# A change to a kernel

A Trainium2 kernel in raw Bass. Each change is traced through the code before it is run; then its result is given, and at the end why.

## The inputs

From the reference program:

~~~python
kernel_name = 'mk_adaln_ffn_d1_seqx_r8_f2ea4c'
~~~

The reference program's inputs, by name, type and shape:

~~~text
x: float32 [32, 32, 256]
itok_B_0_6: int32 [32]
L0_cond_W: float32 [256, 256]
L0_cond_A: float32 [8, 16, 256]
L0_cond_Bm: float32 [8, 256, 16]
L0_cond_scalings: float32 [8]
L0_ffn_w_gate: float32 [8, 256]
L0_ffn_w1: float32 [8, 704, 256]
L0_ffn_w2: float32 [8, 256, 704]
L0_ffn_w3: float32 [8, 704, 256]
~~~

## The kernel

This version passes the check below. Parts that the changes do not touch are left out, as marked.

~~~python
from contextlib import ExitStack
import concourse.bass as bass
from concourse import mybir
P = 128
TOKENS = 1024
DIM = 256
KC = DIM // P
HALF = 512
HALVES = TOKENS // HALF
BATCH, SEQ = 32, 32
ADAPTERS, RANK = 8, 16
EXPERTS = 8
HIDDEN = 704
FULL = HIDDEN // P
TAIL = HIDDEN - FULL * P
TILES = TOKENS // P
PAIRS = EXPERTS // 2
TOP = 2
ITEM_COLS = 2 * KC * P
TAILS_AT = FULL * ITEM_COLS
DOWN_AT = TAILS_AT + KC * 2 * TAIL
W_COLS = DOWN_AT + FULL * DIM
STACK_AT = W_COLS
HI_COLS = W_COLS + DIM
SLOT_COLS = HI_COLS + W_COLS
RING = 4
RING_SHIFT = 2
PIECES = [slice(0, 2 * ITEM_COLS), slice(2 * ITEM_COLS, DOWN_AT), slice(DOWN_AT, W_COLS)]
RAW_LOADS = [16, 16, 48]
PK_A = 0
PK_W = PK_A + KC * P
# ... lines 32 to 38 stand in the diff
WIDTH = [4 * P, 4 * P, 3 * P]
UNITS = [2 * P, 2 * P, P + TAIL]
CHOICES = TOP * TILES
SELECTED = 1
# ... lines 43 to 54 stand in the diff
            0.0031588352285325527, 1.2130615711212158, 310.5437927246094, 39749.59375]
KEY_OFFSET = 8.0 * (1 - LUT_MIN / 2)
ROUND_SIGNED = 1.5 * 2.0 ** 23
ROUND_POSITIVE = 2.0 ** 23
# ... lines 59 to 65 left out
U32 = mybir.dt.uint32
AX_X = mybir.AxisListType.X
# ... lines 68 to 73 stand in the diff
        def ps(name):
            return ctx.enter_context(nc.psum_tensor(name, [P, HALF], F32))
        def sem(name):
            return ctx.enter_context(nc.semaphore(name))
        zeros = sb("zeros", [P, P], F32R)
        ident = sb("ident", [P, P])
        before = sb("before", [P, P], F16)
        ones = sb("ones", [P, P], F16)
        iota_r = sb("iota_r", [P, P, CHOICES], U16)
        iota_s = sb("iota_s", [P, SLOTS + 1, CHOICES], U16)
        token_id = sb("token_id", [P, CHOICES], F16)
        spare_row = sb("spare_row", [P, SLOTS + 1])
# ... lines 86 to 89 left out
        rs = sb("rs", [P, 4, TILES])
# ... lines 91 to 97 left out
        ends_i = sb("ends_i", [P, EXPERTS], I32)
# ... lines 99 to 110 left out
        src_i = sb("src_i", [P, SLOTS + 1], U32)
        dst_a = sb("dst_a", [P, SLOTS + 1])
        dst_b = sb("dst_b", [P, SLOTS + 1])
# ... lines 114 to 119 stand in the diff
        adapter_f = sb("adapter_f", [P, 1])
        adapter_mask = sb("adapter_mask", [P, BATCH])
        rows = sb("rows", [P, SLOTS, DIM])
# ... lines 123 to 128 left out
        tail_hi = [sb(f"tail_hi{i}", [P, DIM], F32R) for i in range(2)]
        raw = sb("raw", [P, HI_COLS])
        stage = rows[:, SLOTS - HI_COLS // DIM:, :].rearrange("p s d -> p (s d)")
        with ExitStack() as early:
            def sb_early(name, shape, dt=F32):
                return early.enter_context(nc.sbuf_tensor(name, shape, dt))
# ... lines 135 to 138 left out
            pk_hi = sb_early("pk_hi", [P, PK_G], F32R)
            pk_lo = sb_early("pk_lo", [P, PK_G], F32R)
# ... lines 141 to 155 stand in the diff
        xt = ps("xt")
# ... lines 157 to 162 stand in the diff
        zeros_ready = sem("zeros_ready")
        consts_ready = sem("consts_ready")
# ... lines 165 to 168 left out
        xa_done = sem("xa_done")
# ... lines 170 to 177 stand in the diff
        logits_made = sem("logits_made")
# ... lines 179 to 188 left out
        src_ready = sem("src_ready")
        dst_done = sem("dst_done")
        dst_ready = sem("dst_ready")
        slots_ready = sem("slots_ready")
# ... lines 193 to 198 stand in the diff
        whi_step = sem("whi_step")
        ring_free = sem("ring_free")
# ... lines 201 to 203 left out
        xs_lo_ready = sem("xs_lo_ready")
        gu_done = sem("gu_done")
        silu_done = sem("silu_done")
        hid_done = sem("hid_done")
        ht_done = sem("ht_done")
        h_hi_ready = sem("h_hi_ready")
        h_lo_ready = sem("h_lo_ready")
        down_done = sem("down_done")
        y_out = sem("y_out")
        scattered = sem("scattered")
        x_back_in = sem("x_back_in")
        y_in = [sem(f"y_in{i}") for i in range(TILES // 2)]
# ... lines 216 to 222 stand in the diff
            return slice(h * HALF, (h + 1) * HALF)
        def as_f32(ap):
            return ap.bitcast(F32)
        def ring_at(e):
            return ((e + RING_SHIFT) % RING) * SLOT_COLS
        def hi_part(e, cols):
            return w_all[:, ring_at(e) + cols.start:ring_at(e) + cols.stop]
        def lo_part(e, cols):
            return w_all[:, ring_at(e) + HI_COLS + cols.start:ring_at(e) + HI_COLS + cols.stop]
        def stack_part(e, half):
# ... lines 233 to 243 stand in the diff
        c_bank = [gu[t // 2][:, (t % 2) * DIM:(t % 2 + 1) * DIM] for t in range(TILES)]
# ... lines 245 to 248 left out
        src_at, occ_at, second_at = 128, 256, 256 + SLOTS + 1
        block = ctx.enter_context(nc.Block())
        @block.sync
        def _(sp):
            for kc in range(KC):
# ... lines 254 to 283 stand in the diff
            nc.gpsimd.memset(as_f32(g_both[:, :, :]), 0.0).then_inc(zeros_ready, 1)
            nc.gpsimd.memset(ident[:, :], 0.0).then_inc(pool_step, 1)
            nc.gpsimd.memset(before[:, :], 1.0).then_inc(pool_step, 1)
            nc.gpsimd.memset(lower[:, :, :], float(P)).then_inc(pool_step, 1)
            nc.gpsimd.iota(adapter_i[:, :], [[0, 1]], base=0, channel_multiplier=1)
            pool.wait_ge(pool_step, 3)
# ... lines 290 to 312 left out
            def gather(s):
                nc.gpsimd.indirect_dma_start(
                    out=rows[:, s, :], out_offset=None, in_=c_dram[:, :],
                    in_offset=bass.IndirectOffsetOnAxis(ap=src_i[:, s:s + 1], axis=0)).then_inc(rows_in[s], 16)
            def low(e, k):
# ... lines 318 to 361 stand in the diff
                    nc.gpsimd.tensor_copy(hi_part(e, cols), raw[:, cols]).then_inc(whi_step, 1)
                    pool.wait_ge(whi_step, steps)
# ... lines 364 to 397 stand in the diff
                if e >= 2:
                    act.wait_ge(w_ready, e - 1)
                copy(tail_hi[e % 2][:, :], raw_tail(e)).then_inc(whi_ready, 1)
            def c_copy(b):
                act.wait_ge(c_done, b + 1)
                copy(c_rows[:, 2 * b:2 * b + 2, :].rearrange("p t d -> p (t d)"), gu[b][:, :]).then_inc(c_out, 1)
                act.wait_ge(c_out, b + 1)
# ... lines 405 to 407 left out
            copy(pk_hi[:, 0:PK_W], pack[:, 0:PK_W]).then_inc(pk_hi_ready, 1)
# ... lines 409 to 418 stand in the diff
            copy(xa_hi[0][:, :], xa[0][:, :]).then_inc(xa_hi_ready, 1)
            act.wait_ge(g_done, 1)
            act.wait_ge(zeros_ready, 2)
# ... lines 422 to 428 stand in the diff
                copy(logits[:, tok_of(h)], logits_at[h]).then_inc(logits_out, 1)
# ... lines 430 to 439 left out
            expert_tail_hi(1)
# ... lines 441 to 448 stand in the diff
                                         bank[:, :].rearrange("p (a k b) -> p a k b", k=2, b=P)[:, :, 0, :],
                                         ACT.Silu).then_inc(silu_done, 1)
                else:
                    nc.scalar.activation(sg[i % 2][:, 0:P], bank[:, 0:P], ACT.Silu)
                    nc.scalar.activation(sg[i % 2][:, P:P + TAIL], bank[:, 2 * P:2 * P + TAIL],
# ... lines 454 to 467 stand in the diff
                if i < ITEMS:
                    silu(i)
                if j == 1 and s + 1 < SLOTS:
# ... lines 471 to 485 stand in the diff
            def chain(ins):
                steps[0] += 1
                ins.then_inc(dve_step, 1)
                dve.wait_ge(dve_step, steps[0])
            def beside(ins):
                steps[0] += 1
                ins.then_inc(dve_step, 1)
# ... lines 493 to 532 left out
            def full(i):
                return rt[:, i, :]
            def by_tile(ap):
                return ap.rearrange("p (t e) -> p t e", e=EXPERTS)
# ... lines 537 to 555 left out
                                    ALU.is_ge).then_inc(picked_ready, 1)
# ... lines 557 to 564 stand in the diff
            chain(nc.vector.tensor_scalar(filled[:, :], filled[:, :], ROUND_POSITIVE, ROUND_POSITIVE,
# ... lines 566 to 597 left out
            nc.vector.tensor_copy(src_i[:, :], xt[:, src_at:src_at + SLOTS + 1]).then_inc(src_ready, 1)
            chain(nc.vector.tensor_scalar(slot_f[:, :], slot_f[:, :], 1.0, float(EXPERTS), ALU.add, ALU.min))
            chain(nc.vector.tensor_tensor(slot_w[:, :], slot_f[:, :], digits[:, :], ALU.mult))
# ... lines 601 to 613 stand in the diff
                return nc.vector.tensor_tensor(lo_part(e, cols), raw[:, cols], as_f32(hi_part(e, cols)), ALU.subtract)
            def expert_tail_lo(e):
                dve.wait_ge(whi_ready, 4 * e + 4)
                nc.vector.tensor_tensor(stack_part(e, 1), raw_tail(e, LOWER), as_f32(tail_hi[e % 2][LOWER, :]),
# ... lines 618 to 627 stand in the diff
                                        as_f32(xs_hi[s % 2][:, :]), ALU.subtract).then_inc(xs_lo_ready, 1)
# ... lines 629 to 636 stand in the diff
                                            bank[:, :].rearrange("p (a k b) -> p a k b", k=2, b=P)[:, :, 1, :],
                                            sg[i % 2][:, :].rearrange("p (a b) -> p a b", b=P),
                                            ALU.mult).then_inc(hid_done, 1)
                else:
                    nc.vector.tensor_tensor(hid[i % HBUFS][:, 0:P], bank[:, P:2 * P], sg[i % 2][:, 0:P], ALU.mult)
                    nc.vector.tensor_tensor(
# ... lines 643 to 645 left out
                        ALU.mult).then_inc(hid_done, 1)
            def hidden_lo(i):
                dve.wait_ge(h_hi_ready, i + 1)
# ... lines 649 to 662 stand in the diff
                                              full(poly).unsqueeze(1).broadcast_to([P, TOP, TILES * EXPERTS]),
# ... lines 664 to 671 left out
                chain(nc.vector.reciprocal(rs[:, total, :], weight_sum[:, :]))
# ... lines 673 to 679 stand in the diff
                if i < ITEMS:
# ... lines 681 to 683 left out
                if 1 <= i <= ITEMS:
# ... lines 685 to 706 stand in the diff
# ... lines 707 to 712 left out
            def adapters(h):
# ... lines 714 to 723 left out
                for kc in range(KC):
                    pe.wait_ge(x_lo_ready, kc + 1 if h == 0 else KC + 1)
# ... lines 726 to 749 stand in the diff
                last.then_inc(g_done, 1)
            def base(t):
# ... lines 752 to 773 left out
            def turn_logits(h):
                pe.wait_ge(logits_out, h + 1)
                for t in range(h * TILES // HALVES, (h + 1) * TILES // HALVES):
                    last = nc.tensor.transpose(turned_logits[:, 2 * EXPERTS * t:2 * EXPERTS * (t + 1)],
# ... lines 778 to 784 stand in the diff
# ... lines 785 to 824 left out
            last.then_inc(dst_done, 1)
            pe.wait_ge(c_out, TILES // 2)
            for _ in range(KEEP_WARM):
# ... lines 828 to 835 stand in the diff
            def moving(at, offset, count):
                cols = w_all[:, bass.ds(at + offset, count * 2 * P)]
                return cols.rearrange("p (a b) -> p a b", b=2 * P)[:, :, 0:P]
            def gate_up(i, at):
                s, j = step_of(i)
                if j == 0:
# ... lines 842 to 849 stand in the diff
                stay_hi, stay_lo = xs_hi[s % 2], xs_lo[s % 2]
                for kc in range(KC):
# ... lines 852 to 857 stand in the diff
                    last = nc.tensor.matmul(out, stay_lo[:, kc * P:(kc + 1) * P], moving(at, first + kc * P, n),
                                            start=False, stop=kc == KC - 1)
# ... lines 860 to 867 stand in the diff
                last.then_inc(ht_done, 1)
            def down(i, at):
                s, j = step_of(i)
                pe.wait_ge(h_lo_ready, i + 1)
                if i == 0:
                    pe.wait_ge(dst_ready, 1)
                elif j == 0:
                    pe.wait_ge(y_out, s)
                out = ya[:, 0:DIM]
                for q in range(2):
                    stay_hi = h_hi[i % HBUFS][:, q * P:(q + 1) * P]
                    stay_lo = h_lo[i % HBUFS][:, q * P:(q + 1) * P]
                    if j == 2 and q == 1:
                        w_stack = w_all[:, bass.ds(at + STACK_AT, DIM)]
                        nc.tensor.matmul(out, stay_hi, w_stack, start=False, stop=False)
                        last = nc.tensor.matmul(out, stay_lo, w_stack, start=False, stop=True)
                    else:
                        cols = DOWN_AT + (2 * j + q) * DIM
                        w_h = w_all[:, bass.ds(at + cols, DIM)]
                        w_l = w_all[:, bass.ds(at + HI_COLS + cols, DIM)]
                        nc.tensor.matmul(out, stay_hi, w_l, start=j == q == 0, stop=False)
                        nc.tensor.matmul(out, stay_hi, w_h, start=False, stop=False)
                        last = nc.tensor.matmul(out, stay_lo, w_h, start=False, stop=False)
                last.then_inc(down_done, 1)
            def load_words():
# ... lines 893 to 933 stand in the diff
    from concourse.bass_utils import run_bass_kernel_spmd
    def chunked(a):
        return a.reshape(KC, P, *a.shape[1:]).swapaxes(0, 1)
    x = np.asarray(inputs["x"]).reshape(TOKENS, DIM)
    scal = np.repeat(np.asarray(inputs["L0_cond_scalings"]), RANK).reshape(P, 1)
    pack = np.concatenate([
        chunked(np.asarray(inputs["L0_cond_A"]).reshape(ADAPTERS * RANK, DIM).T).reshape(P, KC * P),
# ... lines 941 to 947 stand in the diff
    full = np.stack([gate[:, :, :body], up[:, :, :body]])
    full = full.reshape(2, EXPERTS, KC, P, FULL, P).transpose(1, 3, 4, 0, 2, 5).reshape(EXPERTS, P, TAILS_AT)
# ... lines 950 to 969 left out
~~~

## The check

Each version is built for the chip and then run in the instruction-level simulator with its race detector on. The run must end, and the outputs must be finite and agree with the reference within bounds. A version can fail by a data race, a semaphore race, a deadlock, NaN or inf, wrong values, a read of memory that it has not written, or a refusal by the build. The simulator fills memory that was never written with NaN and refuses most reads of bytes that still belong to an earlier tile.

## Change 1, to the kernel above

~~~diff
--- before.py
+++ after.py
@@ -32,7 +32,9 @@
 PK_B = PK_W + KC * DIM
 PK_G = PK_B + DIM
 PK_S = PK_G + KC * EXPERTS
-PK_COLS = PK_S + 1
+PK_WT = PK_S + 1
+PK_BT = PK_WT + KC * DIM
+PK_COLS = PK_BT + KC * P
 SLOTS = (TOP * TOKENS + EXPERTS * (P - 1)) // P
 STEPS = 3
 ITEMS = SLOTS * STEPS
@@ -43,12 +45,17 @@
 GU_BANKS = 4
 HBUFS = 3
 WARM_UP = 11
+DIRECT = 3
+SENT = SLOTS - DIRECT
 KEEP_WARM = 16
 PER_WORD = 6
 WORDS = (SLOTS + 1) // PER_WORD
 BITS = 4
-GATHERED = [(0, 4), (4, 10), (10, 16), (16, SLOTS)]
+GATHERED = [(0, 4), (4, 6), (6, 10), (10, 14), (14, 18), (18, 21), (21, SLOTS), (SLOTS, SLOTS)]
+SCATTERED = {4: (0, 2), 5: (2, 5), 6: (5, 6), 7: (6, 7)}
+PACE = 44
 STAGED = 1
+STAGED_LOW = 3
 Q_IN = 128.0
 LUT_MIN = -128.0
 EXP_POLY = [1.2659316303564871e-11, 9.735014572243017e-09, 6.169693278934574e-06,
@@ -68,6 +75,7 @@
 def moe_kernel(nc, x_dram, pack_dram, idx_dram, w_dram, wtail_dram, comb_dram, out_dram):
     c_dram = nc.dram_tensor("cond_rows", (TOKENS, DIM), F32, kind="Internal").ap()
     y_dram = nc.dram_tensor("expert_rows", (TOP * TOKENS + SLOTS * P, DIM), F32, kind="Internal").ap()
+    share_dram = nc.dram_tensor("shares", (P * TOP * TILES, 1), F32, kind="Internal").ap()
     with ExitStack() as ctx:
         def sb(name, shape, dt=F32):
             return ctx.enter_context(nc.sbuf_tensor(name, shape, dt))
@@ -114,6 +122,9 @@
         dst_i = sb("dst_i", [P, SLOTS + 1], U32)
         weight = sb("weight", [P, CHOICES])
         weight_sum = sb("weight_sum", [P, TILES])
+        share_at = sb("share_at", [P, 3, DIRECT], U32)
+        share = sb("share", [P, DIRECT])
+        place = sb("place", [P, DIRECT])
         idx = sb("idx", [P, BATCH], I32)
         idx_f = sb("idx_f", [P, BATCH])
         adapter_i = sb("adapter_i", [P, 1], I32)
@@ -141,15 +152,25 @@
             xa = [sb_early(f"xa{i}", [P, HALF]) for i in range(HALVES)]
             xa_hi = [sb_early(f"xa_hi{i}", [P, HALF], F32R) for i in range(HALVES)]
             xa_lo = [sb_early(f"xa_lo{i}", [P, HALF], F32R) for i in range(HALVES)]
-            w_t = sb_early("w_t", [P, KC, KC, P])
-            b_t = sb_early("b_t", [P, KC, P])
             c_rows = sb_early("c_rows", [P, TILES, DIM])
             g_both = sb_early("g_both", [P, KC + 1, P], F32R)
             logits = sb_early("logits", [P, TOKENS])
+        with ExitStack() as under:
+            at_stack = ((STAGED_LOW + RING_SHIFT) % RING) * SLOT_COLS + STACK_AT
+            under.enter_context(nc.sbuf_tensor("under_raw_low", [P, at_stack], F32))
+            raw_low_tail = under.enter_context(nc.sbuf_tensor("raw_low_tail", [P, DIM], F32))
+            raw_low = under.enter_context(nc.sbuf_tensor("raw_low", [P, W_COLS], F32))
         w_all = sb("w_all", [P, RING * SLOT_COLS], F32R)
         y_back = rows[:, 0:TOP * TILES, :].rearrange("p (k t) d -> p k t d", k=TOP)
         x_back = raw[:, 0:KC * TOKENS].rearrange("p (c t) -> p c t", c=KC)
         out_sb = raw[:, KC * TOKENS:2 * KC * TOKENS].rearrange("p (c t) -> p c t", c=KC)
+        here = ((EXPERTS // 2 + RING_SHIFT) % RING) * SLOT_COLS
+        hot_out = w_all[:, here:here + DIRECT * TOKENS].rearrange("p (l t) -> p l t", l=DIRECT)
+        here += DIRECT * TOKENS
+        y_hi = w_all[:, here:here + DIRECT * DIM].rearrange("p (l d) -> p l d", l=DIRECT)
+        here += DIRECT * DIM
+        y_lo = w_all[:, here:here + DIRECT * DIM].rearrange("p (l d) -> p l d", l=DIRECT)
+        tokens = iota_r[:, 0:TOKENS // CHOICES, :].rearrange("p a b -> p (a b)")
         gu = [ps(f"gu{i}") for i in range(GU_BANKS)]
         ht = [ps(f"ht{i}") for i in range(2)]
         ya = ps("ya")
@@ -157,6 +178,7 @@
         x_in = [sem(f"x_in{i}") for i in range(3)]
         pack_a_in = sem("pack_a_in")
         pack_in = sem("pack_in")
+        pack_w_in = sem("pack_w_in")
         idx_in = sem("idx_in")
         raw_in = [sem(f"raw_in{k}") for k in range(len(PIECES))]
         pool_step = sem("pool_step")
@@ -170,8 +192,6 @@
         xa_masked = sem("xa_masked")
         xa_hi_ready = sem("xa_hi_ready")
         xa_lo_ready = sem("xa_lo_ready")
-        turned = sem("turned")
-        turned_out = sem("turned_out")
         g_done = sem("g_done")
         g_hi_ready = sem("g_hi_ready")
         g_lo_ready = sem("g_lo_ready")
@@ -193,6 +213,7 @@
         rows_in = [sem(f"rows_in{s}") for s in range(SLOTS)]
         whi_ready = sem("whi_ready")
         stage_in = [sem(f"stage_in{k}") for k in range(len(PIECES))]
+        raw_low_in = [sem(f"raw_low_in{k}") for k in range(len(PIECES))]
         raw_free = [sem(f"raw_free{k}") for k in range(len(PIECES))]
         w_split0 = sem("w_split0")
         w_ready = sem("w_ready")
@@ -216,7 +237,13 @@
         y1_scaled = sem("y1_scaled")
         mixed = sem("mixed")
         weight_ready = sem("weight_ready")
-        out_turned = sem("out_turned")
+        rows_zeroed = sem("rows_zeroed")
+        share_out = sem("share_out")
+        share_at_ready = sem("share_at_ready")
+        share_in = sem("share_in")
+        places_ready = sem("places_ready")
+        y_hi_ready = sem("y_hi_ready")
+        joined = sem("joined")
         out_ready = sem("out_ready")
         out_stored = sem("out_stored")
         def tok_of(h):
@@ -233,11 +260,13 @@
             at = ring_at(e) + STACK_AT
             return w_all[half * TAIL:(half + 1) * TAIL, at:at + DIM]
         def from_raw(e):
-            return stage if e == STAGED else raw
+            return stage if e == STAGED else raw_low if e == STAGED_LOW else raw
         def raw_tail(e, part=slice(0, P)):
-            return from_raw(e)[part, W_COLS:HI_COLS]
+            return raw_low_tail[part, :] if e == STAGED_LOW else from_raw(e)[part, W_COLS:HI_COLS]
+        def landed_of(e):
+            return stage_in if e == STAGED else raw_low_in if e == STAGED_LOW else raw_in
         def turn_of(e):
-            return e if e < STAGED else e - 1
+            return 0 if e in (STAGED, STAGED_LOW) else e - (e > STAGED) - (e > STAGED_LOW)
         LOWER = slice(TAIL, 2 * TAIL)
         def step_of(i):
             return i // STEPS, i % STEPS
@@ -254,30 +283,38 @@
                 sp.dma_start(x[:, kc, 0:HALF], x_dram[:, kc, 0:HALF]).then_inc(x_in[kc], 16)
             sp.dma_start(x[:, :, HALF:], x_dram[:, :, HALF:]).then_inc(x_in[2], 16)
             def raw_weights(e):
-                into, landed = (stage, stage_in) if e == STAGED else (raw, raw_in)
+                landed = landed_of(e)
                 for k, cols in enumerate(PIECES):
-                    if e != STAGED and turn_of(e):
+                    if turn_of(e):
                         sp.wait_ge(raw_free[k], turn_of(e))
-                    sp.dma_start(into[:, cols], w_dram[e, :, cols]).then_inc(landed[k], 16)
+                    sp.dma_start(from_raw(e)[:, cols], w_dram[e, :, cols]).then_inc(landed[k], 16)
                 for half in range(2):
                     sp.dma_start(raw_tail(e, slice(half * TAIL, (half + 1) * TAIL)),
                                  wtail_dram[e // 2, (e % 2) * TAIL:(e % 2 + 1) * TAIL, :]).then_inc(landed[2], 16)
-            for e in range(EXPERTS):
+            raw_weights(0)
+            raw_weights(1)
+            sp.wait_ge(rows_in[1], 16)
+            raw_weights(2)
+            raw_weights(STAGED_LOW)
+            sp.dma_start(y_dram[0:TOP * TOKENS, :].rearrange("(p r) (h d) -> p (r h) d", p=P, h=KC),
+                         as_f32(zeros[:, :]).unsqueeze(1).broadcast_to(
+                             [P, TOP * TILES * KC, P])).then_inc(rows_zeroed, 16)
+            for e in range(4, EXPERTS):
                 raw_weights(e)
             for k in range(len(PIECES)):
-                sp.wait_ge(raw_free[k], EXPERTS - 1)
+                sp.wait_ge(raw_free[k], EXPERTS - 2)
             sp.dma_start(x_back, x_dram[:, :, :]).then_inc(x_back_in, 16)
-            sp.wait_ge(scattered, 16 * SLOTS)
+            sp.wait_ge(scattered, 16 * SENT)
             back = y_dram[0:TOP * TOKENS, :].rearrange("(k t p) d -> k p t d", k=TOP, p=P)
             for b in range(TILES // 2):
                 for k in range(TOP):
                     sp.dma_start(y_back[:, k, 2 * b:2 * b + 2, :],
                                  back[k, :, 2 * b:2 * b + 2, :]).then_inc(y_in[b], 16)
-            for b in range(TILES // 2):
+            for b in range(KC * HALVES):
                 sp.wait_ge(out_ready, b + 1)
-                tok = slice(2 * b * P, (2 * b + 2) * P)
-                sp.dma_start(out_dram[:, :, tok], out_sb[:, :, tok]).then_inc(out_stored, 16)
-            sp.wait_ge(out_stored, 16 * (TILES // 2))
+                h, c = b // KC, b % KC
+                sp.dma_start(out_dram[:, c, tok_of(h)], out_sb[:, c, tok_of(h)]).then_inc(out_stored, 16)
+            sp.wait_ge(out_stored, 16 * KC * HALVES)
         @block.gpsimd
         def _(pool):
             nc.gpsimd.memset(as_f32(zeros[:, :]), 0.0).then_inc(zeros_ready, 1)
@@ -318,44 +355,58 @@
                 cols = PIECES[k]
                 return nc.gpsimd.tensor_tensor(lo_part(e, cols), from_raw(e)[:, cols], as_f32(hi_part(e, cols)),
                                                ALU.subtract)
-            def tail_low(e, gathered):
-                for s in range(*gathered):
+            def gathered_beside(e, k):
+                return range(GATHERED[e][0] + k, GATHERED[e][1], len(PIECES))
+            def tail_low(e):
+                recent = gathered_beside(e - 1, 2) if e > 1 else range(*GATHERED[0])
+                for s in [*recent, *gathered_beside(e, 0), *gathered_beside(e, 1)]:
                     pool.wait_ge(rows_in[s], 16)
+                if e in SCATTERED:
+                    pool.wait_ge(scattered, 16 * (SCATTERED[e][0] + min(2, SCATTERED[e][1] - SCATTERED[e][0])))
                 return nc.gpsimd.tensor_tensor(stack_part(e, 1), raw_tail(e, LOWER), as_f32(tail_hi[e % 2][LOWER, :]),
                                                ALU.subtract)
-            pool.wait_ge(whi_ready, 1)
-            low(0, 0).then_inc(w_split0, 1)
-            pool.wait_ge(w_split0, 1)
-            pool.sem_inc(raw_free[0], 1)
             pool.wait_ge(src_ready, 1)
             pool.wait_ge(c_stored, 16 * (TILES // 2))
             for s in range(*GATHERED[0]):
                 gather(s)
-            for e in (1, 2):
+            def scatter(s):
+                pool.wait_ge(dst_ready, 1)
+                pool.wait_ge(rows_zeroed, 16)
+                pool.wait_ge(y_out, s + 1)
+                nc.gpsimd.indirect_dma_start(
+                    out=y_dram[:, :], out_offset=bass.IndirectOffsetOnAxis(ap=dst_i[:, s:s + 1], axis=0),
+                    in_=rows[:, s, :], in_offset=None).then_inc(scattered, 16)
+            def beside_piece(e, k):
+                for s in gathered_beside(e, k):
+                    gather(s)
+                if e in SCATTERED and SCATTERED[e][0] + k < SCATTERED[e][1]:
+                    scatter(SCATTERED[e][0] + k)
+            pool.wait_ge(w_ready, 1)
+            for e in (1, 2, 3):
                 for k in range(len(PIECES)):
                     pool.wait_ge(whi_ready, 4 * e + k + 1)
                     ins = low(e, k)
                     if k == 2:
                         ins.then_inc(low_done, 1)
-                    elif e != STAGED:
+                    elif from_raw(e) is raw:
                         ins.then_inc(raw_free[k], 1)
+                    if k < 2:
+                        beside_piece(e, k)
                 pool.wait_ge(low_done, e)
                 pool.wait_ge(whi_ready, 4 * e + 4)
                 pool.wait_ge(w_ready, e)
-                tail_low(e, GATHERED[e - 1]).then_inc(w_ready, 1)
+                tail_low(e).then_inc(w_ready, 1)
                 pool.wait_ge(w_ready, e + 1)
-                if e != STAGED:
+                if from_raw(e) is raw:
                     pool.sem_inc(raw_free[2], 1)
-                for s in range(*GATHERED[e]):
-                    gather(s)
+                beside_piece(e, 2)
             steps = 0
-            for e in range(3, EXPERTS):
-                if e >= RING:
-                    pool.wait_ge(slots_ready, 1)
-                    last = nc.gpsimd.value_load(ends_i[0:1, e - RING:e - RING + 1], min_val=1, max_val=SLOTS)
-                    pool.wait_ge(down_done, last * STEPS)
-                    pool.sem_inc(ring_free, 1)
-                    pool.wait_ge(ring_free, e - RING + 1)
+            for e in range(RING, EXPERTS):
+                pool.wait_ge(slots_ready, 1)
+                last = nc.gpsimd.value_load(ends_i[0:1, e - RING:e - RING + 1], min_val=1, max_val=SLOTS)
+                pool.wait_ge(down_done, last * STEPS)
+                pool.sem_inc(ring_free, 1)
+                pool.wait_ge(ring_free, e - RING + 1)
                 for k, cols in enumerate(PIECES):
                     steps += 1
                     pool.wait_ge(raw_in[k], RAW_LOADS[k] * (turn_of(e) + 1))
@@ -364,34 +415,42 @@
                     ins = low(e, k)
                     if k < 2:
                         ins.then_inc(raw_free[k], 1)
+                        beside_piece(e, k)
                 steps += 2
                 nc.gpsimd.tensor_copy(tail_hi[e % 2][:, :], raw_tail(e)).then_inc(whi_step, 1)
                 nc.gpsimd.tensor_copy(stack_part(e, 0), raw_tail(e, slice(0, TAIL))).then_inc(whi_step, 1)
                 pool.wait_ge(whi_step, steps)
-                tail_low(e, GATHERED[e - 1] if e - 1 < len(GATHERED) else (0, 0)).then_inc(w_ready, 1)
+                tail_low(e).then_inc(w_ready, 1)
                 pool.wait_ge(w_ready, e + 1)
                 pool.sem_inc(raw_free[2], 1)
-                if e < len(GATHERED):
-                    for s in range(*GATHERED[e]):
-                        gather(s)
-            pool.wait_ge(dst_ready, 1)
-            for s in range(SLOTS):
-                pool.wait_ge(y_out, s + 1)
+                beside_piece(e, 2)
+            nc.gpsimd.iota(tokens, [[1, TOKENS]], base=0, channel_multiplier=0,
+                           allow_small_or_imprecise_dtypes=True).then_inc(pool_step, 1)
+            pool.wait_ge(share_at_ready, 1)
+            pool.wait_ge(share_out, 16)
+            for l in range(DIRECT):
                 nc.gpsimd.indirect_dma_start(
-                    out=y_dram[:, :], out_offset=bass.IndirectOffsetOnAxis(ap=dst_i[:, s:s + 1], axis=0),
-                    in_=rows[:, s, :], in_offset=None).then_inc(scattered, 16)
+                    out=share[:, l:l + 1], out_offset=None, in_=share_dram[:, :],
+                    in_offset=bass.IndirectOffsetOnAxis(ap=share_at[:, 2, l:l + 1], axis=0)).then_inc(share_in, 16)
+            for s in range(SCATTERED[EXPERTS - 1][1], SENT):
+                pool.wait_ge(hid_done, s + PACE)
+                scatter(s)
+            pool.wait_ge(pool_step, 4)
+            for l in range(DIRECT):
+                nc.gpsimd.tensor_scalar(hot_out[:, l, :], tokens, place[:, l:l + 1], None,
+                                        ALU.is_equal).then_inc(places_ready, 1)
         @block.scalar
         def _(act):
             act.dma_start(pack[:, 0:PK_W], pack_dram[:, 0:PK_W]).then_inc(pack_a_in, 16)
-            act.dma_start(pack[:, PK_W:], pack_dram[:, PK_W:]).then_inc(pack_in, 16)
+            act.dma_start(pack[:, PK_G:], pack_dram[:, PK_G:]).then_inc(pack_in, 16)
             act.dma_start(idx[:, :], idx_dram[:, :]).then_inc(idx_in, 16)
+            act.dma_start(pack[:, PK_W:PK_G], pack_dram[:, PK_W:PK_G]).then_inc(pack_w_in, 16)
             nc.scalar.preload_act_table(ACT.Silu)
             def copy(out, in_):
                 return nc.scalar.activation(out, in_, ACT.Copy)
             def expert_hi(e, k):
                 cols = PIECES[k]
-                act.wait_ge(stage_in[k] if e == STAGED else raw_in[k],
-                            RAW_LOADS[k] * (1 if e == STAGED else turn_of(e) + 1))
+                act.wait_ge(landed_of(e)[k], RAW_LOADS[k] * (turn_of(e) + 1))
                 copy(hi_part(e, cols), from_raw(e)[:, cols]).then_inc(whi_ready, 1)
             def expert_tail_hi(e):
                 copy(stack_part(e, 0), raw_tail(e, slice(0, TAIL)))
@@ -409,10 +468,6 @@
             for kc in range(KC):
                 act.wait_ge(x_in[kc], 16)
                 copy(x_hi[:, kc, 0:HALF], x[:, kc, 0:HALF]).then_inc(x_hi_ready, 1)
-            act.wait_ge(turned, 1)
-            copy(w_t[:, :, :, :].rearrange("p a b c -> p (a b c)"), xt[:, :]).then_inc(turned_out, 1)
-            act.wait_ge(turned, 2)
-            copy(b_t[:, :, :].rearrange("p a b -> p (a b)"), gu[3][:, 0:DIM]).then_inc(turned_out, 1)
             act.wait_ge(x_in[2], 16)
             copy(x_hi[:, :, HALF:], x[:, :, HALF:]).then_inc(x_hi_ready, 1)
             act.wait_ge(xa_masked, 1)
@@ -422,7 +477,7 @@
             copy(g_both[:, :, 0:EXPERTS], g_at.rearrange("p (c e) -> p c e", e=EXPERTS)).then_inc(g_hi_ready, 1)
             act.wait_ge(xa_masked, 2)
             copy(xa_hi[1][:, :], xa[1][:, :]).then_inc(xa_hi_ready, 1)
-            act.wait_ge(pack_in, 16)
+            act.wait_ge(pack_w_in, 16)
             copy(pk_hi[:, PK_W:], pack[:, PK_W:PK_G]).then_inc(pk_hi_ready, 1)
             for h in range(HALVES):
                 act.wait_ge(logits_made, h + 1)
@@ -441,8 +496,6 @@
             def silu(i):
                 s, j = step_of(i)
                 act.wait_ge(gu_done, i + 1)
-                if i >= 2:
-                    act.wait_ge(hid_done, i - 1)
                 bank = gu[i % GU_BANKS]
                 if j < 2:
                     nc.scalar.activation(sg[i % 2][:, :].rearrange("p (a b) -> p a b", b=P),
@@ -454,14 +507,20 @@
                                          ACT.Silu).then_inc(silu_done, 1)
             def slot_hi(s):
                 act.wait_ge(xt_done, s + 1)
-                if s >= 2:
-                    act.wait_ge(gu_done, STEPS * (s - 1))
                 copy(xs_hi[s % 2][:, :], xt[:, 0:DIM]).then_inc(xs_hi_ready, 1)
             def hidden_hi(i):
                 act.wait_ge(ht_done, i + 1)
-                if i >= HBUFS:
-                    act.wait_ge(down_done, i - HBUFS + 1)
                 copy(h_hi[i % HBUFS][:, :], ht[i % 2][:, 0:2 * P]).then_inc(h_hi_ready, 1)
+            def scale_first(b):
+                act.wait_ge(y_in[b], 32)
+                for t in (2 * b, 2 * b + 1):
+                    nc.scalar.activation(y_back[:, 0, t, :], y_back[:, 0, t, :], ACT.Copy,
+                                         scale=weight[:, t:t + 1]).then_inc(y1_scaled, 1)
+            def direct_hi(s):
+                act.wait_ge(down_done, STEPS * (s + 1))
+                act.wait_ge(share_in, 16 * DIRECT)
+                nc.scalar.activation(y_hi[:, s - SENT, :], ya[:, 0:DIM], ACT.Copy,
+                                     scale=share[:, s - SENT:s - SENT + 1]).then_inc(y_hi_ready, 1)
             slot_hi(0)
             for i in range(ITEMS + 1):
                 s, j = step_of(i)
@@ -471,15 +530,22 @@
                     slot_hi(s + 1)
                 if i >= 1:
                     hidden_hi(i - 1)
-                if 3 <= i < 6:
-                    expert_hi(2, i - 3)
+                if 2 <= i < 5:
+                    expert_hi(2, i - 2)
                 if i == 5:
                     expert_tail_hi(2)
-            act.wait_ge(weight_ready, 1)
-            for t in range(TILES):
-                act.wait_ge(y_in[t // 2], 32)
-                nc.scalar.activation(y_back[:, 0, t, :], y_back[:, 0, t, :], ACT.Copy,
-                                     scale=weight[:, t:t + 1]).then_inc(y1_scaled, 1)
+                if 5 <= i < 8:
+                    expert_hi(3, i - 5)
+                if i == 8:
+                    expert_tail_hi(3)
+                if i == 12:
+                    act.wait_ge(weight_ready, 1)
+                    act.dma_start(share_dram.rearrange("(p j) o -> p (j o)", p=P), weight[:, :]).then_inc(share_out, 16)
+                if j == 1 and SENT <= s - 1:
+                    direct_hi(s - 1)
+                if ITEMS - 4 <= i < ITEMS:
+                    scale_first(i - (ITEMS - 4))
+            direct_hi(SLOTS - 1)
         @block.vector
         def _(dve):
             steps = [0]
@@ -557,8 +623,12 @@
             beside(nc.vector.tensor_tensor(by_tile(mask[:, 0, :]), by_tile(full(key)), spread(key_1), ALU.is_equal))
             chain(nc.vector.tensor_tensor(by_tile(mask[:, 1, :]), by_tile(full(key)), spread(key_2), ALU.is_equal))
             chain(nc.vector.tensor_scalar(full(poly), full(z), EXP_POLY[0], None, ALU.mult))
-            for c in EXP_POLY[1:-2]:
+            for c in EXP_POLY[1:-1]:
                 chain(nc.vector.scalar_tensor_tensor(full(poly), full(poly), c, full(z), ALU.add, ALU.mult))
+            chain(nc.vector.tensor_scalar(full(poly), full(poly), EXP_POLY[-1], -0.5, ALU.add, ALU.add))
+            chain(nc.vector.tensor_scalar(full(poly), full(poly), ROUND_POSITIVE, ROUND_POSITIVE,
+                                          ALU.add, ALU.subtract))
+            chain(nc.vector.tensor_reduce(rs[:, total, :], by_tile(full(poly)), AX_X, ALU.add))
             dve.wait_ge(ranks_done, 1)
             chain(nc.vector.tensor_scalar(filled[:, :], xt[:, rank_cols:rank_cols + EXPERTS], 1.0 / P,
                                           (P - 1.0) / (2 * P), ALU.mult, ALU.add))
@@ -601,13 +671,23 @@
             chain(nc.vector.tensor_reduce(words_f[:, :], slot_w[:, :].rearrange("p (w i) -> p w i", i=PER_WORD),
                                           AX_X, ALU.add))
             nc.vector.tensor_copy(words[:, :], words_f[:, :]).then_inc(slots_ready, 1)
-            dve.wait_ge(dst_done, 1)
-            dve.wait_ge(src_ready, 1)
-            beside(nc.vector.scalar_tensor_tensor(dst_a[:, :], ya[:, second_at:second_at + SLOTS + 1], float(TOKENS),
-                                                  src_i[:, :], ALU.mult, ALU.add))
-            chain(nc.vector.scalar_tensor_tensor(dst_b[:, :], ya[:, occ_at:occ_at + SLOTS + 1], 1.0,
-                                                 spare_row[:, :], ALU.subtract, ALU.mult))
-            nc.vector.tensor_tensor(dst_i[:, :], dst_a[:, :], dst_b[:, :], ALU.subtract).then_inc(dst_ready, 1)
+            def destinations():
+                dve.wait_ge(dst_done, 1)
+                dve.wait_ge(src_ready, 1)
+                beside(nc.vector.scalar_tensor_tensor(dst_a[:, :], ya[:, second_at:second_at + SLOTS + 1],
+                                                      float(TOKENS), src_i[:, :], ALU.mult, ALU.add))
+                chain(nc.vector.scalar_tensor_tensor(dst_b[:, :], ya[:, occ_at:occ_at + SLOTS + 1], 1.0,
+                                                     spare_row[:, :], ALU.subtract, ALU.mult))
+                nc.vector.tensor_tensor(dst_i[:, :], dst_a[:, :], dst_b[:, :], ALU.subtract).then_inc(dst_ready, 1)
+                beside(nc.vector.tensor_tensor(place[:, :], src_i[:, SENT:SLOTS], dst_b[:, SENT:SLOTS], ALU.subtract))
+                beside(nc.vector.tensor_scalar(share_at[:, 0, :], src_i[:, SENT:SLOTS], P - 1, 4,
+                                               ALU.bitwise_and, ALU.logical_shift_left))
+                chain(nc.vector.tensor_scalar(share_at[:, 1, :], src_i[:, SENT:SLOTS], 7, None,
+                                              ALU.logical_shift_right))
+                chain(nc.vector.tensor_tensor(share_at[:, 1, :], share_at[:, 1, :], share_at[:, 0, :], ALU.add))
+                nc.vector.scalar_tensor_tensor(share_at[:, 2, :], ya[:, second_at + SENT:second_at + SLOTS],
+                                               float(TILES), share_at[:, 1, :],
+                                               ALU.mult, ALU.add).then_inc(share_at_ready, 1)
             def expert_lo(e, k):
                 cols = PIECES[k]
                 dve.wait_ge(whi_ready, 4 * e + k + 1)
@@ -618,10 +698,6 @@
                                         ALU.subtract).then_inc(w_ready, 1)
                 dve.wait_ge(w_ready, e + 1)
                 dve.sem_inc(raw_free[2], 1)
-            dve.wait_ge(w_split0, 1)
-            expert_lo(0, 1).then_inc(w_split0, 1)
-            dve.wait_ge(w_split0, 2)
-            dve.sem_inc(raw_free[1], 1)
             def slot_lo(s):
                 dve.wait_ge(xs_hi_ready, s + 1)
                 nc.vector.tensor_tensor(xs_lo[s % 2][:, :], xt[:, 0:DIM],
@@ -629,8 +705,6 @@
             def hidden(i):
                 s, j = step_of(i)
                 dve.wait_ge(silu_done, i + 1)
-                if i >= HBUFS:
-                    dve.wait_ge(ht_done, i - HBUFS + 1)
                 bank = gu[i % GU_BANKS]
                 if j < 2:
                     nc.vector.tensor_tensor(hid[i % HBUFS][:, :].rearrange("p (a b) -> p a b", b=P),
@@ -649,14 +723,21 @@
                 nc.vector.tensor_tensor(h_lo[i % HBUFS][:, :], ht[i % 2][:, 0:2 * P], as_f32(h_hi[i % HBUFS][:, :]),
                                         ALU.subtract).then_inc(h_lo_ready, 1)
             def slot_out(s):
-                dve.wait_ge(down_done, STEPS * (s + 1))
-                nc.vector.tensor_copy(rows[:, s, :], ya[:, 0:DIM]).then_inc(y_out, 1)
+                if s < SENT:
+                    dve.wait_ge(down_done, STEPS * (s + 1))
+                    nc.vector.tensor_copy(rows[:, s, :], ya[:, 0:DIM]).then_inc(y_out, 1)
+                else:
+                    dve.wait_ge(y_hi_ready, s - SENT + 1)
+                    nc.vector.scalar_tensor_tensor(y_lo[:, s - SENT, :], ya[:, 0:DIM],
+                                                   share[:, s - SENT:s - SENT + 1], as_f32(y_hi[:, s - SENT, :]),
+                                                   ALU.mult, ALU.subtract).then_inc(y_out, 1)
+            def mix(b):
+                for t in (2 * b, 2 * b + 1):
+                    dve.wait_ge(y1_scaled, t + 1)
+                    nc.vector.scalar_tensor_tensor(y_back[:, 1, t, :], y_back[:, 1, t, :],
+                                                   weight[:, TILES + t:TILES + t + 1], y_back[:, 0, t, :],
+                                                   ALU.mult, ALU.add).then_inc(mixed, 1)
             def weights_of_choices():
-                chain(nc.vector.scalar_tensor_tensor(full(poly), full(poly), EXP_POLY[-2], full(z), ALU.add, ALU.mult))
-                chain(nc.vector.tensor_scalar(full(poly), full(poly), EXP_POLY[-1], -0.5, ALU.add, ALU.add))
-                chain(nc.vector.tensor_scalar(full(poly), full(poly), ROUND_POSITIVE, ROUND_POSITIVE,
-                                              ALU.add, ALU.subtract))
-                chain(nc.vector.tensor_reduce(rs[:, total, :], by_tile(full(poly)), AX_X, ALU.add))
                 chain(nc.vector.tensor_scalar(rs[:, total, :], rs[:, total, :], 1.0, None, ALU.max))
                 chain(nc.vector.reciprocal(rs[:, most, :], rs[:, total, :]))
                 chain(nc.vector.tensor_tensor(masked[:, :, :], mask[:, :, :],
@@ -673,7 +754,14 @@
                 nc.vector.tensor_tensor(by_choice, by_choice,
                                         rs[:, total, :].unsqueeze(1).broadcast_to([P, TOP, TILES]),
                                         ALU.mult).then_inc(weight_ready, 1)
+            for k in range(2):
+                expert_lo(0, k).then_inc(w_split0, 1)
+                dve.wait_ge(w_split0, k + 1)
+                dve.sem_inc(raw_free[k], 1)
+            destinations()
             weights_of_choices()
+            expert_lo(0, 2)
+            expert_tail_lo(0)
             slot_lo(0)
             for i in range(ITEMS + 2):
                 s, j = step_of(i)
@@ -685,22 +773,14 @@
                     hidden_lo(i - 1)
                 if i >= 4 and j == 1:
                     slot_out(s - 1)
-                if i == 0:
-                    expert_lo(0, 2)
-                    expert_tail_lo(0)
-            dve.wait_ge(weight_ready, 1)
-            for t in range(TILES):
-                dve.wait_ge(y1_scaled, t + 1)
-                nc.vector.scalar_tensor_tensor(y_back[:, 1, t, :], y_back[:, 1, t, :], weight[:, TILES + t:TILES + t + 1],
-                                               y_back[:, 0, t, :], ALU.mult, ALU.add).then_inc(mixed, 1)
-                if t % 2 == 1:
-                    b = t // 2
-                    tok = slice(2 * b * P, (2 * b + 2) * P)
-                    dve.wait_ge(out_turned, b + 1)
-                    if b == 0:
-                        dve.wait_ge(x_back_in, 16)
-                    nc.vector.tensor_tensor(out_sb[:, :, tok], gu[b][:, :].rearrange("p (c t) -> p c t", c=KC),
-                                            x_back[:, :, tok], ALU.add).then_inc(out_ready, 1)
+                if ITEMS - 4 <= i < ITEMS:
+                    mix(i - (ITEMS - 4))
+            dve.wait_ge(x_back_in, 16)
+            for b in range(KC * HALVES):
+                h, c = b // KC, b % KC
+                dve.wait_ge(joined, b + 1)
+                nc.vector.tensor_tensor(out_sb[:, c, tok_of(h)], gu[b][:, :], x_back[:, c, tok_of(h)],
+                                        ALU.add).then_inc(out_ready, 1)
         @block.tensor
         def _(pe):
             wide_zeros = zeros[:, :].unsqueeze(1).broadcast_to([P, HALF // P, P])
@@ -726,24 +806,12 @@
                     last = nc.tensor.matmul(ht[h][:, :], small(PK_A, P, P, kc)[0], x_lo[:, kc, tok],
                                             start=False, stop=kc == KC - 1)
                 last.then_inc(xa_done, 1)
-            def turn_small():
-                pe.wait_ge(consts_ready, 1)
+            def router_of_x():
                 pe.wait_ge(pack_in, 16)
-                for oc in range(KC):
-                    for kc in range(KC):
-                        at = PK_W + kc * DIM + oc * P
-                        last = nc.tensor.transpose(xt[:, (oc * KC + kc) * P:(oc * KC + kc + 1) * P],
-                                                   pack[:, at:at + P], ident[:, :])
-                last.then_inc(turned, 1)
-                for oc in range(KC):
-                    last = nc.tensor.transpose(gu[3][:, oc * P:(oc + 1) * P],
-                                               pack[:, PK_B + oc * P:PK_B + (oc + 1) * P], ident[:, :])
-                last.then_inc(turned, 1)
-            def router_of_x():
-                pe.wait_ge(turned_out, 2)
                 for c in range(KC + 1):
                     for oc in range(KC):
-                        w_c = w_t[:, oc, c, :] if c < KC else b_t[:, oc, :]
+                        at = PK_WT + oc * DIM + c * P if c < KC else PK_BT + oc * P
+                        w_c = pack[:, at:at + P]
                         last = nc.tensor.matmul(g_at[:, c * EXPERTS:(c + 1) * EXPERTS], w_c,
                                                 pack[:, PK_G + oc * EXPERTS:PK_G + (oc + 1) * EXPERTS],
                                                 start=oc == 0, stop=oc == KC - 1, skip_group_check=True)
@@ -778,7 +846,6 @@
                                                logits[0:2 * EXPERTS, t * P:(t + 1) * P],
                                                ident[0:2 * EXPERTS, 0:2 * EXPERTS])
                 return last
-            turn_small()
             adapters(0)
             router_of_x()
             adapters(1)
@@ -828,8 +895,6 @@
                 nc.tensor.matmul(gu[GU_BANKS - 1][:, :], zeros[:, :], wide_zeros, start=True, stop=True)
             def turn_slot(s):
                 pe.wait_ge(rows_in[s], 16)
-                if s >= 1:
-                    pe.wait_ge(xs_lo_ready, s)
                 for kc in range(KC):
                     last = nc.tensor.transpose(xt[:, kc * P:(kc + 1) * P], rows[:, s, kc * P:(kc + 1) * P], ident[:, :])
                 last.then_inc(xt_done, 1)
@@ -842,8 +907,6 @@
                     pe.wait_ge(xs_hi_ready, s + 1)
                 if i < GU_BANKS:
                     pe.wait_ge(c_out, i + 1)
-                else:
-                    pe.wait_ge(hid_done, i - GU_BANKS + 1)
                 out = gu[i % GU_BANKS][:, 0:WIDTH[j]]
                 n = WIDTH[j] // P
                 first = j * 2 * ITEM_COLS
@@ -852,6 +915,8 @@
                     for part in (HI_COLS, 0):
                         nc.tensor.matmul(out, stay_hi[:, kc * P:(kc + 1) * P], moving(at, part + first + kc * P, n),
                                          start=kc == 0 and part == HI_COLS, stop=False)
+                if j == 2 and s + 1 < SLOTS:
+                    at_of[s + 1] = slot_code(s + 1)
                 if j == 0:
                     pe.wait_ge(xs_lo_ready, s + 1)
                 for kc in range(KC):
@@ -860,8 +925,6 @@
                 last.then_inc(gu_done, 1)
             def turn_hidden(i):
                 pe.wait_ge(hid_done, i + 1)
-                if i >= 2:
-                    pe.wait_ge(h_lo_ready, i - 1)
                 for q in range(2):
                     last = nc.tensor.transpose(ht[i % 2][:, q * P:(q + 1) * P], hid[i % HBUFS][:, q * P:(q + 1) * P],
                                                ident[:, :])
@@ -893,41 +956,60 @@
                 pe.wait_ge(slots_ready, 1)
                 return [nc.tensor.value_load(words[0:1, w:w + 1], min_val=0, max_val=(1 << (BITS * PER_WORD)) - 1)
                         for w in range(WORDS)]
-            def slot_base(s):
-                if s == 0:
-                    return ring_at(0)
+            def slot_code(s):
                 code = pe.snap((word[s // PER_WORD] >> (BITS * (s % PER_WORD))) & ((1 << BITS) - 1))
-                pe.wait_ge(w_ready, code)
-                return pe.snap(((code + (RING_SHIFT - 1)) & (RING - 1)) * SLOT_COLS)
+                return code, pe.snap(((code + (RING_SHIFT - 1)) & (RING - 1)) * SLOT_COLS)
+            def join(b, l, first=False, last=False):
+                h, c = b // KC, b % KC
+                for part in (y_lo, y_hi):
+                    ins = nc.tensor.matmul(gu[b][:, :], part[:, l, c * P:(c + 1) * P], hot_out[:, l, tok_of(h)],
+                                           start=first and part is y_lo, stop=last and part is y_hi,
+                                           skip_group_check=True)
+                return ins
+            def turn_sent(t):
+                pe.wait_ge(mixed, t + 1)
+                for c in range(KC):
+                    b = t // (TILES // HALVES) * KC + c
+                    at = t % (TILES // HALVES) * P
+                    nc.tensor.matmul(gu[b][:, at:at + P], y_back[:, 1, t, c * P:(c + 1) * P], ident[:, :],
+                                     is_transpose=True, start=False, stop=False, skip_group_check=True)
             word = load_words()
-            at_of = {}
+            at_of = {0: (None, ring_at(0))}
             turn_slot(0)
             for i in range(ITEMS + 2):
                 s, j = step_of(i)
                 if i < ITEMS:
-                    if j == 0:
-                        at_of[s] = slot_base(s)
+                    code, at = at_of[s]
+                    if j == 0 and s:
+                        pe.wait_ge(w_ready, code)
                     if i == 0:
                         pe.wait_ge(w_split0, 1)
                     if i == 1:
                         pe.wait_ge(w_split0, 2)
-                    gate_up(i, at_of[s])
+                    gate_up(i, at)
                 if j == 1 and s + 1 < SLOTS:
                     turn_slot(s + 1)
+                if i == ITEMS:
+                    pe.wait_ge(places_ready, DIRECT)
+                    pe.wait_ge(y_out, SENT + 1)
+                    for b in range(1, KC * HALVES):
+                        join(b, 0, first=True)
                 if 1 <= i <= ITEMS:
                     turn_hidden(i - 1)
+                if i == ITEMS + 1:
+                    join(0, 0, first=True)
+                    pe.wait_ge(y_out, SLOTS - 1)
+                    for b in range(KC * HALVES):
+                        join(b, 1)
                 if i >= 2:
                     if i == 2:
                         pe.wait_ge(w_ready, 1)
-                    down(i - 2, at_of[(i - 2) // STEPS])
-            for b in range(TILES // 2):
-                pe.wait_ge(mixed, 2 * b + 2)
-                for c in range(KC):
-                    for t in range(2):
-                        at = (c * 2 + t) * P
-                        last = nc.tensor.transpose(gu[b][:, at:at + P], y_back[:, 1, 2 * b + t, c * P:(c + 1) * P],
-                                                   ident[:, :])
-                last.then_inc(out_turned, 1)
+                    down(i - 2, at_of[(i - 2) // STEPS][1])
+            for t in range(TILES):
+                turn_sent(t)
+            pe.wait_ge(y_out, SLOTS)
+            for b in range(KC * HALVES):
+                join(b, DIRECT - 1, last=True).then_inc(joined, 1)
 def kernel(**inputs):
     import numpy as np
     import concourse.bacc as bacc
@@ -941,7 +1023,10 @@
         chunked(np.asarray(inputs["L0_cond_W"]).T).reshape(P, KC * DIM),
         np.asarray(inputs["L0_cond_Bm"]).transpose(0, 2, 1).reshape(ADAPTERS * RANK, DIM),
         chunked(np.asarray(inputs["L0_ffn_w_gate"]).T).reshape(P, KC * EXPERTS),
-        scal], axis=1)
+        scal,
+        chunked(np.asarray(inputs["L0_cond_W"])).reshape(P, KC * DIM),
+        chunked(np.asarray(inputs["L0_cond_Bm"]).transpose(1, 0, 2).reshape(DIM, ADAPTERS * RANK)).reshape(P, KC * P)],
+        axis=1)
     w1, w2, w3 = (np.asarray(inputs[f"L0_ffn_w{i}"]) for i in (1, 2, 3))
     body = FULL * P
     gate, up = w1.transpose(0, 2, 1), w3.transpose(0, 2, 1)
~~~

### Trace

1. Hunks in order.
   - Constants: `PK_WT`, `PK_BT`, `DIRECT = 3`, `SENT`, `GATHERED`, `SCATTERED`, `PACE`, `STAGED_LOW = 3`.
   - Memory: `share_dram`, `share_at`, `share`, `place`; `w_t` and `b_t` go; `raw_low` and `raw_low_tail` lie under `w_all`; `hot_out`, `y_hi`, `y_lo` are views of `w_all`, and `tokens` of `iota_r`.
   - Semaphores: `pack_w_in`, `raw_low_in`, `rows_zeroed`, share, places and join names; `turned`, `out_turned` go.
   - SP: weight order, zero fill, per-chunk output.
   - Pool: gathers and scatters between pieces, share gathers, one-hots.
   - ACT: waits removed, expert 3 split, `direct_hi`, `scale_first`.
   - DVE: `destinations`, expert 0's low parts, `mix`, direct `slot_out`.
   - PE: untransposed router operands, waits removed, `join`, `turn_sent`.
   - Host: two more pack blocks.

2. Sizes. `SLOTS` = 3064//128 = 23, `SENT` = 20, `ITEMS` = 69. `TAIL` = 64. `ITEM_COLS` 512, `TAILS_AT` 2560, `DOWN_AT` 2816, `W_COLS` 4096, `HI_COLS` 4352, `SLOT_COLS` 8448. Pack: `PK_G` 1024, `PK_S` 1040, `PK_WT` 1041, `PK_BT` 1553, `PK_COLS` 1809. The host concatenation has the same order and widths.

3. Are the removed waits still implied? `silu(i)` overwrites `sg[i % 2]`, read by `hidden(i-2)`. PE ran `turn_hidden(i-2)` in trip i-1, which waits `hid_done` i-1, before `gate_up(i)`; `gu_done` i+1 therefore covers it. `gate_up(4)` reuses bank 0, and trip 1 has waited `hid_done` 1. `turn_hidden(2)` is in trip 3, after `down(0)` waited `h_lo_ready` 1. `hidden_hi(3)` needs `down(0)`, issued in trip 2, before `turn_hidden(3)` in trip 4; the Trainium skill (TensorE: Matmul & The Clock Gate) says matmuls complete in program order. `turn_slot(s)` follows `gate_up` of slot s-1, which waited `xs_lo_ready` s. The last trip follows the same pattern.

4. Does PE write bank `ya` while DVE still reads it? `dst_ready` fires before the `share_at[:, 2, :]` operation reads `ya` columns 300 to 302. `down(0)` also executes `pe.wait_ge(h_lo_ready, i + 1)`, and `hidden_lo(0)` comes after `destinations()` on the FIFO DVE queue. That line closes it.

5. Do scatters deadlock the weight stream? In e=4, scatters 0 and 1 need slots 0 and 1. In e=5, scatter 4 needs slot 4, while five experts are ready; each has at least one slot by `min_val=1`. Scatter 5 comes with six ready, scatter 6 with seven. The `scattered` thresholds are 32, 64, 96, 112; at each wait, nothing later has been issued. The last scatter, 19, needs `hid_done` 63 and `y_out` 20, both reached before ACT's first `scale_first` at i=65.

6. Are the direct operands written and ordered? ACT exports `weight` after `weight_ready`; Pool waits `share_out` and gathers three columns; `direct_hi` waits 48. The index is (token & 127)*16 + token>>7 + 8*second, matching `[P, 16]`. For an unoccupied row, `place` is src plus the spare row; on the visible formula this is meant to match no token. The spare contents are omitted.

7. Are the joins ordered? At i=69, banks 1 to 3 belonged to items 65 to 67, the last passed by `turn_hidden(67)` in trip 68. Bank 0 waits until trip 70. Joins wait `y_out` 21, 22 and 23 for l = 0, 1, 2. `turn_sent` is an fp32 transpose with start=False onto a bank with partial sums. The Trainium skill (PSUM — Partial Sum Buffer) says 1- and 2-byte transposes never accumulate and that an fp32 one sets the bits; whether it adds, it does not say. This remains a risk to values. `pool_step` reaching 4 exactly at the iota depends on omitted lines 290 to 312.

8. Do the zero fill and final reload hold? 128 x 32 x 128 elements cover 2048 x 256. `rows_zeroed` precedes each scatter, and the reload waits `scattered` 320. `raw` is used by experts 0, 2, 4, 5, 6, 7: six releases, matching `EXPERTS - 2`.

9. Where does `raw_low` land? Expert 3's ring slot is (3+2)%4 = 1, base 8448. `at_stack` = 8448+4096 = 12544, so `raw_low_tail` is columns 12544 to 12799 and `raw_low` 12800 to 16895. `lo_part(3)` starts at 8448+4352 = 12800: the same bytes. `stack_part(3, ·)` is 12544 to 12799, the same bytes as `raw_low_tail`. The early tenants were consumed before `rows_in[1]`, which SP waits. Landing is therefore ordered, and the low subtraction of expert 3 overwrites each source element in place.

10. Who reads the tail after it is overwritten? For e=3, `expert_tail_hi` runs at i=8. First: `copy(stack_part(e, 0), raw_tail(e, slice(0, TAIL)))` writes partitions 0 to 63, columns 12544 to 12799, with no increment. Then: `act.wait_ge(w_ready, e - 1)`, that is 2. Then: `copy(tail_hi[e % 2][:, :], raw_tail(e))` reads all 128 partitions of those same columns. For e=1 and e=2 the source is `stage` or `raw`, distinct from `stack_part`, so no such dependency existed. For e=3, the second copy reads on partitions 0 to 63 what the first just wrote.

11. Does any wait order that pair? `w_ready` 2 comes from Pool's `tail_low(1)`, which depends on `whi_ready` 8, long before i=8's copy. The first copy increments nothing and no other ACT copy stands between the two, so no wait ahead of the second copy can observe it. The queue is FIFO, which orders issue. The Trainium skill (VectorE: DVE Perf Modes) reports cases of same-engine read-after-write without a semaphore as stale, including a ScalarE accumulator output used as the next op's `scale` operand, and says AWS's compiler treats a same-engine read-after-write as needing a semaphore. The kernel's own `chain` and `pool.wait_ge(whi_step, steps)` carry such waits. Only `tail_hi[LOWER, :]` is used later, so the values would survive; the unordered overlap itself remains.

12. Is the lower half safe? Partitions 64 to 127 are read by ACT, then rewritten by Pool's `tail_low(3)` after `whi_ready` 16, which the second copy raises. That part closes.

13. Weighing. The overlap of `raw_low_tail` with `stack_part(3, 0)` gives an unsignalled ACT write followed by an ACT read on every schedule, met at item 8, before the joins. Behind it rank the accumulating fp32 transpose and the unseen `pool_step` increments. The forecast is a data race on the tail columns of expert 3; the doubt is whether the detector counts two consecutive ACT instructions as ordered.

Verdict before the run: it fails with a data race (chance of passing: 36 in 100).

### Result

The version failed with a data race.

~~~text
RaceCondition: Single-core race (core 0)
READ(raw_low_tail) without proper synchronization with prior op WRITE(w_all) which is Activation instruction #65, but this READ is only synchronized with Activation instructions through #58.
Prior Instruction I-702 : ACT Activation out=[dt.float32r@w_all_set+12544:[[33792, 64], [1, 256]]] in=[dt.float32@raw_low_tail_set:[[256, 64], [1, 256]], 0, 1, 0] func=ActivationFunctionType.Copy 
Current Instruction I-704 : ACT Activation wait:S[w_ready]>=2 out=[dt.float32r@tail_hi1_set:[[256, 128], [1, 256]]] in=[dt.float32@raw_low_tail_set:[[256, 128], [1, 256]], 0, 1, 0] func=ActivationFunctionType.Copy  update:S[whi_ready]++1
~~~

## Trying a fix

Steps 10 and 11 found it: I-702 is the unsignalled `stack_part(3, 0)` copy at `w_all` column 12544, I-704 the `tail_hi1` copy reading 128 partitions of `raw_low_tail`, synchronized only through #58. Only `LOWER` is consumed, so narrowing the second copy removes the overlap.

~~~diff
--- before.py
+++ after.py
@@ -457,5 +457,5 @@
                 if e >= 2:
                     act.wait_ge(w_ready, e - 1)
-                copy(tail_hi[e % 2][:, :], raw_tail(e)).then_inc(whi_ready, 1)
+                copy(tail_hi[e % 2][LOWER, :], raw_tail(e, LOWER)).then_inc(whi_ready, 1)
             def c_copy(b):
                 act.wait_ge(c_done, b + 1)
~~~

The second copy now touches partitions 64 to 127 and the first 0 to 63, so they share no bytes and need no wait. `whi_ready` keeps its count, and both printed tail subtractions read only `LOWER`. No space is added. The remaining risks lie beyond this fault: a left-out reader of the upper `tail_hi` half, the accumulating fp32 transpose in `turn_sent`, and the `pool_step` count. They keep the estimate moderate. Chance of passing: 69 in 100.

The patched version passed the check.

The run confirms that the two ACT copies, narrowed to disjoint partitions, clear the race, and that no other fault stops the check; the patched version was not run on a chip. The patch cures the fault with no added order and gives up only the copy of rows 0 to 63 of `tail_hi`, which no printed line reads. "Only `LOWER` is consumed" is proven for printed lines alone.

## Why change 1 failed

The deciding rule is that a read-after-write between two ACT instructions needs a wait or an explicit drain. The same two ACT lines stand in the passing kernel; there `raw_tail` was `stage` or `raw`, apart from the stack columns.

On a chip a stale read could reach only rows 0 to 63 of `tail_hi`, which `expert_tail_lo` and `tail_low` do not take, so the output would not be harmed (not run).

The trace in hindsight. Steps 9 to 11 decided it: they put `raw_low_tail` on `stack_part(3, ·)` and found no wait for the first copy.

Step 5 is false twice. "scatter 4 needs slot 4, while five experts are ready": it is issued by `beside_piece(e, 2)` after `pool.wait_ge(w_ready, e + 1)`, so six are ready. "each has at least one slot by `min_val=1`": that bounds only the loaded `ends_i` value, not each expert's count.

Step 13's doubt is settled: the detector does not take two consecutive ACT instructions as ordered. The accumulating transpose of step 7 also stands in the patched version, so it clears the check, though a chip is not settled. Step 7's `pool_step` doubt rested on left-out lines, and the tenants of step 9 partly did; the patched version passed with both.

To carry over. When a staging buffer is laid over its own destination, list every instruction that reads it and check whether an earlier instruction, on the same engine or another, has already written any of those bytes as the destination.
